# A change to a kernel

A Trainium2 kernel in raw Bass. Each change is traced through the code before it is run; then its result is given, and at the end why.

## The inputs

From the reference program:

~~~python
kernel_name = 'mk_gnn_preln_d2_gnn_r16_206b36'
~~~

The reference program's inputs, by name, type and shape:

~~~text
x: float32 [6250, 128]
src: int32 [200000]
dst: int32 [200000]
edge_attr_16: float32 [200000, 16]
L0_gnn_W1l: float32 [256, 128]
L0_gnn_W1r: float32 [256, 128]
L0_gnn_b1: float32 [256]
L0_gnn_W2l: float32 [128, 256]
L0_gnn_W2r: float32 [128, 256]
L0_gnn_b2: float32 [128]
L0_gnn_gamma: float32 [128]
L0_gnn_beta: float32 [128]
L1_gnn_W: float32 [128, 128]
L1_gnn_W_edge: float32 [16, 128]
L1_gnn_att_src: float32 [4, 32]
L1_gnn_att_dst: float32 [4, 32]
L1_gnn_att_edge: float32 [4, 32]
L1_gnn_bias: float32 [128]
~~~

## The kernel

This version passes the check below. Parts that the changes do not touch are left out, as marked.

~~~python
from contextlib import ExitStack
import concourse.bass as bass
import numpy as np
from concourse import mybir
from concourse.alu_op_type import AluOpType as ALU
F32 = mybir.dt.float32
I32 = mybir.dt.int32
BF16 = mybir.dt.bfloat16
I16 = mybir.dt.int16
ACT = mybir.ActivationFunctionType
AX = mybir.AxisListType
DVE_ONLY = (mybir.EngineType.DVE,)
P = 128
N_NODES, D = 6250, 128
N_EDGES, D_EDGE = 200000, 16
D_HID = 256
HEADS, C_HEAD = 4, 32
N_BLK = -(-N_NODES // P)
QUAD = 4
NB = -(-N_BLK // QUAD) * QUAD
TAIL = N_NODES - (N_BLK - 1) * P
J = 15
TRI = 3
NT = J // TRI
MAX_CHUNKS = (N_EDGES + N_BLK * (P - 1)) // P
N_GRP = 2 * -(-MAX_CHUNKS // (2 * J))
KC = -(-N_GRP * J // P)
NK = KC * P
# ... lines 29 to 31 left out
HW = C_HEAD + 1
XW = HEADS * HW
MW = XW + 2 * HEADS
BIG = float(2.0 ** 100)
EPS = 1e-5
SLOPE = 0.2
EP, ES = 125, 32
E_STEPS = N_EDGES // (EP * ES)
assert E_STEPS * EP * ES == N_EDGES and 2 * E_STEPS <= N_GRP
def hold(eng, semaphore, value):
    eng.wait_ge(semaphore, value)
    eng.nop(nofuse=True)
class Chain:
    def __init__(self, eng, semaphore, i=None, per=0):
        self.eng, self.semaphore, self.i, self.per, self.n = eng, semaphore, i, per, 0
    def count(self):
        return self.n if self.i is None else self.i * self.per + self.n
    def link(self, ins, alone=False):
        ins.then_inc(self.semaphore, 1)
        self.n += 1
        if alone:
            hold(self.eng, self.semaphore, self.count())
        else:
            self.eng.wait_ge(self.semaphore, self.count())
    def end(self):
        assert self.i is None or self.n == self.per, (self.n, self.per)
def build(nc, x, src, dst, edge_attr, W1l, W1r, b1, W2l, W2r, b2, gamma, beta,
          W, W_edge, att_src, att_dst, att_edge, bias, out, dbg=None, stop=99):
    with ExitStack() as top:
        stages = []
        def sb(name, shape, dt=F32, at=top):
            return at.enter_context(nc.sbuf_tensor(f"{name}_{len(stages)}", shape, dt))
        def ps(name, shape, at):
            return at.enter_context(nc.psum_tensor(f"{name}_{len(stages)}", shape, F32))
        def sem(name, at):
            return at.enter_context(nc.semaphore(f"{name}_{len(stages)}"))
        src_pad = nc.dram_tensor("src_pad", [E_PAD], I32).ap()
        dst_pad = nc.dram_tensor("dst_pad", [E_PAD], I32).ap()
# ... lines 70 to 75 stand in the diff
        ADST = sb("ADST", [P, NB, HEADS])
        SRC = sb("SRC", [P, NK], I32)
# ... lines 78 to 84 stand in the diff
        ident = sb("ident", [P, P])
        rowi = sb("rowi", [P, P])
        coli = sb("coli", [P, 1])
        ones = sb("ones", [P, P])
# ... lines 89 to 102 left out
        def prepare(at, block):
# ... lines 104 to 111 left out
            s_d = sem("p_d", at)
            s_p = sem("p_p", at)
# ... lines 114 to 126 left out
            rows = sb("rows", [P, KC, P], I32, at)
# ... lines 128 to 150 left out
            GE = sb("GE", [P, NK], F32, at)
            BK = sb("BK", [P, NK], F32, at)
# ... lines 153 to 241 left out
            def _(dve):
                own = sem("p_own", at)
                n = [0]
                def link(ins):
                    n[0] += 1
                    ins.then_inc(own, 1)
                    dve.wait_ge(own, n[0])
                steps = [0]
                def step(ins=None):
                    steps[0] += 1
                    ins.then_inc(s_d, 1)
                    dve.wait_ge(s_d, steps[0])
# ... lines 254 to 275 left out
                dve.wait_ge(s_p, 1)
# ... lines 277 to 285 left out
                dve.wait_ge(s_p, 2)
# ... lines 287 to 290 left out
                dve.wait_ge(s_p, 3)
# ... lines 292 to 295 left out
                dve.wait_ge(s_p, 4)
                step(dve.tensor_copy(dq[0:N_BLK, 0:1], psm[0:N_BLK, 3:4]))
                dve.wait_ge(s_p, 5)
                link(dve.tensor_tensor(ek[:], kpc[:], psm[:, 4:4 + 2 * KC:2], ALU.add))
                link(dve.tensor_scalar(ek[:], ek[:], float(N_EDGES), None, ALU.min))
                link(dve.tensor_copy(eki[:], ek[:]))
                link(dve.tensor_scalar(ek4i[:], ek[:], float(HEADS), None, ALU.mult))
                step(dve.tensor_scalar(ek1i[:], ek[:], 1.0, None, ALU.add))
# ... lines 304 to 310 stand in the diff
                    link(dve.tensor_copy(rowsf[:], rows_i[:]))
                    step(dve.tensor_copy(rowsf[:, 0, :], rows_i[:, 0, :]))
                    for i in range(NTURN):
                        w = min(4, KC - 4 * i) * P
                        dve.wait_ge(s_p, s0 + i)
# ... lines 316 to 350 left out
            def _(pe):
# ... lines 352 to 354 left out
                pe.matmul(psm[0:N_BLK, 1:2], eqd[0:N_BLK + 1, 0:N_BLK], start[0:N_BLK + 1, :],
                          start=True, stop=True).then_inc(s_p, 1)
                pe.wait_ge(s_d, 6)
                pe.matmul(psm[0:N_BLK, 2:3], lt[0:N_BLK, 0:N_BLK], nch[0:N_BLK, :],
                          start=True, stop=True).then_inc(s_p, 1)
                pe.wait_ge(s_d, 7)
                pe.matmul(psm[0:N_BLK, 3:4], equ[0:N_BLK, 0:N_BLK], q[0:N_BLK, :],
                          start=True, stop=True).then_inc(s_p, 1)
                pe.wait_ge(s_d, 8)
                for c in range(KC):
                    mm = pe.matmul(psm[:, 4 + 2 * c:6 + 2 * c], GE[0:N_BLK, c * P:(c + 1) * P], dq[0:N_BLK, :],
                                   start=True, stop=True)
                mm.then_inc(s_p, 1)
                for c in range(4):
                    mm = pe.matmul(psb[:, c, 0:NK // 4], ones[0:N_BLK, :], GE[0:N_BLK, c * NK // 4:(c + 1) * NK // 4],
                                   start=True, stop=True)
                mm.then_inc(s_p, 1)
                for t, s in enumerate((11, 13, 15)):
                    pe.wait_ge(s_d, s)
                    for i in range(NTURN):
                        if t * NTURN + i >= 2:
                            pe.wait_ge(s_e, t * NTURN + i - 1)
                        for c in range(4 * i, min(4 * i + 4, KC)):
                            mm = pe.transpose(pst[:, i % 2, (c % 4) * P:(c % 4) * P + P], rowsf[:, c, :], ident[:])
                        mm.then_inc(s_p, 1)
                pe.wait_ge(s_w, 16 * 21)
                pe.wait_ge(s_d, 10)
                for m in range(2):
                    pe.transpose(psb[:, 0, m * P:m * P + P], wl[:, m, :], ident[:])
                    pe.transpose(psb[:, 0, (2 + m) * P:(3 + m) * P], wr[:, m, :], ident[:])
                    pe.transpose(psb[:, 1, 2 * m * P:(2 * m + 1) * P], w2l[:, m * P:m * P + P], ident[:])
# ... lines 386 to 395 stand in the diff
            s_v = sem("n_v", at)
            s_a = sem("n_a", at)
            s_h = sem("n_h", at)
            s_t = sem("n_t", at)
            own = sem("n_own", at)
# ... lines 401 to 408 left out
            def _(sp):
                half = full // 2
                xb = x[0:full * P].rearrange("(b p) f -> p b f", p=P)
                sp.dma_start(X[:, 0:half, :], xb[:, 0:half, :]).then_inc(s_x, 16)
                sp.wait_ge(s_z, 1)
                sp.dma_start(X[0:TAIL, full, :], x[full * P:, :]).then_inc(s_x, 16)
# ... lines 415 to 418 left out
                sp.wait_ge(s_t, 16 * (NB // QUAD))
            @block.scalar
            def _(act):
                half = full // 2
                xb = x[0:full * P].rearrange("(b p) f -> p b f", p=P)
                act.dma_start(X[:, half:full, :], xb[:, half:, :]).then_inc(s_x, 16)
# ... lines 425 to 452 left out
        def gather_sums(table, edge_terms):
            def body(at, block):
# ... lines 455 to 461 left out
                idx = sb("idx", [P, 2, J], I32, at)
                G = sb("G", [P, 2, J, D + 1], F32, at)
                OH = sb("OH", [P, 2, J, P], F32, at)
# ... lines 465 to 524 left out
                def _(pe):
# ... lines 526 to 552 left out
                    if edge_terms:
                        pe.sem_inc(s_et, 2)
                        pe.sem_inc(s_eo, 1)
# ... lines 556 to 562 left out
                def _(dve):
                    def one_hot(g, u):
                        dve.wait_ge(s_m, g * NT + NT)
                        dve.tensor_tensor(OH[:, u], rowi[:, None, :].to_broadcast([P, J, P]),
                                          REL[:, bass.ds(g * J, J)][:, :, None].to_broadcast([P, J, P]),
                                          ALU.is_equal).then_inc(s_o, 1)
                    dve.memset(G[:, :, :, D:], 1.0).then_inc(s_one, 1)
                    dve.memset(ACC[:], 0.0).then_inc(s_one, 1)
                    dve.wait_ge(s_one, 2)
                    dve.sem_inc(s_c, 2)
                    dve.wait_ge(s_m, NT)
                    dve.tensor_tensor(OH[:, 0], rowi[:, None, :].to_broadcast([P, J, P]),
                                      REL[:, 0:J][:, :, None].to_broadcast([P, J, P]),
                                      ALU.is_equal).then_inc(s_o, 1)
                    with dve.Fori(0, N_GRP // 2) as i:
                        for u in range(2):
                            g = 2 * i + u
                            one_hot(g + 1, 1 - u)
                            c = Chain(dve, own, i, 2 * (J - NT))
                            c.n = u * (J - NT)
# ... lines 583 to 589 stand in the diff
                                a = ACC[:, bass.ds(blk[j % 8], 1), 0:D + 1]
                                k = (NT * u + j // TRI) % 2, (j % TRI) * MW
                                add = dve.tensor_tensor(a, psu[:, k[0], k[1]:k[1] + D + 1][:, None, :], a, ALU.add)
                                if j % TRI == TRI - 1:
                                    add.then_inc(s_c, 1)
                                    dve.wait_ge(s_c, g * NT + j // TRI + 3)
# ... lines 596 to 599 left out
        def hidden(at, block):
            PAIR = 2
# ... lines 602 to 606 left out
            s_p = sem("d_p", at)
            s_h = sem("d_h", at)
            s_o = sem("d_o", at)
            s_y = sem("d_y", at)
            s_b = sem("d_b", at)
            s_d = [sem(f"d_d{u}", at) for u in range(2)]
            s_r = sem("d_r", at)
            s_d = sem("d_d", at)
            s_f = sem("d_f", at)
# ... lines 616 to 618 left out
            own = sem("d_own", at)
            A2 = sb("A2", [P, 2, PAIR, D], F32, at)
            H2 = sb("H2", [P, 2, PAIR, D], F32, at)
            TT = sb("TT", [P, 2, 2 * PAIR * D], F32, at)
            HID = sb("HID", [P, 2, 2, PAIR * P], F32, at)
# ... lines 624 to 627 left out
            pt = ps("pt", [P, 2, 512], at)
# ... lines 629 to 658 left out
                def step(t, u, ahead=True, following=True):
                    if ahead:
                        hold(act, s_t, t + 1)
                        stage_h(t + 2, u)
                    if following:
                        act.wait_ge(s_t, t + 2)
                        act.wait_ge(s_p, t + 1)
                        act.copy(TT[:, 1 - u], pt[:, 1 - u]).then_inc(s_e, 1)
                    act.wait_ge(s_p, t + 2)
                    act.wait_ge(s_o, t + 1)
                    for m in range(2):
                        last = act.activation(HID[:, u, m], ph[:, u, m * 256:(m + 1) * 256], ACT.Relu,
                                              bias=b1c[:, m:m + 1])
                    last.then_inc(s_h, 1)
# ... lines 673 to 767 left out
        def second_norm(at, block):
            NQ = NB // QUAD
# ... lines 770 to 774 left out
            s_p = sem("s_p", at)
            s_x = sem("s_x", at)
            s_d = sem("s_d", at)
            own = sem("s_own", at)
# ... lines 779 to 783 left out
            V = sb("V", [P, 2, QUAD, D], F32, at)
            HT = sb("HT", [P, 2, QUAD * P], F32, at)
            pt = ps("pt", [P, 2, 512], at)
            pw = ps("pw", [P, 2, 2, 512], at)
            WA = XW + HEADS
            tab = x_tab.rearrange("(b p) f -> p b f", p=P)
            @block.sync
            def _(sp):
                with sp.Fori(0, NQ) as i:
# ... lines 793 to 799 stand in the diff
                        step(2 * i + u, u, i)
                step(NQ - 1, 0, NQ // 2)
            @block.scalar
            def _(act):
# ... lines 804 to 807 left out
                def products(q, u, i):
                    act.wait_ge(s_t, q + 1)
                    act.wait_ge(s_p, q + 1)
                    act.copy(HT[:, u], pt[:, u]).then_inc(s_e, 1)
                    act.wait_ge(s_p, q + 3)
# ... lines 813 to 818 left out
                    last.then_inc(s_x, 1)
                def step(q, u, i):
                    deviations(q, u, i)
                    products(q, u, i)
                quads(act, step)
            @block.tensor
            def _(pe):
                def step(q, u, i):
                    pe.wait_ge(s_h, q + 1)
                    pe.wait_ge(s_x, q + 1)
                    for n in range(QUAD):
                        mm = pe.transpose(pt[:, u, n * P:n * P + P], V[:, u, n], ident[:])
                    mm.then_inc(s_t, 1)
                    pe.wait_ge(s_e, q + 1)
                    for n in range(QUAD):
                        mm = pe.matmul(pw[:, u, n // 2, (n % 2) * WA:(n % 2 + 1) * WA], HT[:, u, n * P:n * P + P],
                                       WX[:], start=True, stop=True)
                    mm.then_inc(s_p, 1)
# ... lines 837 to 840 left out
            def _(dve):
                def step(q, u, i):
                    c = Chain(dve, own, q, 12)
                    quad = bass.ds(q * QUAD, QUAD)
                    wide = [P, QUAD, D]
                    def norm(n, t, blocks):
                        for b in range(QUAD):
                            last = dve.bn_stats(st[:, b, :], blocks(b))
                        c.link(last, alone=True)
                        for b in range(QUAD):
                            last = dve.bn_aggr(mv[:, b, :], st[:, b, :])
                        last.then_inc(s_v, 1)
                        dve.wait_ge(s_v, 2 * q + n + 1)
                        c.link(dve.tensor_tensor(t, blocks(None), mv[:, :, 0:1].to_broadcast(wide), ALU.subtract))
                        dve.wait_ge(s_a, 2 * q + n + 1)
                        c.link(dve.reciprocal(rs[:], sd[:]))
                    r = rs[:, :, None].to_broadcast(wide)
                    c.link(dve.tensor_tensor(U[:], ACC[:, quad, 0:D], RCNT[:, quad][:, :, None].to_broadcast(wide),
                                             ALU.mult))
                    c.link(dve.tensor_tensor(U[:], U[:], H[:, quad, 0:D], ALU.add), alone=True)
                    norm(0, U[:], lambda b: U[:] if b is None else U[:, b])
                    c.link(dve.tensor_tensor(U[:], U[:], r, ALU.mult))
                    c.link(dve.tensor_tensor(U[:], U[:], gam[:, None, :].to_broadcast(wide), ALU.mult))
                    c.link(dve.tensor_tensor(U[:], U[:], bet[:, None, :].to_broadcast(wide), ALU.add))
                    c.link(dve.tensor_tensor(X[:, quad, :], X[:, quad, :], U[:], ALU.add), alone=True)
                    norm(1, U[:], lambda b: X[:, quad] if b is None else X[:, bass.ds(q * QUAD + b, 1), :])
                    dve.wait_ge(s_x, q + 1)
                    dve.scalar_tensor_tensor(V[:, u], U[:], 0.0, r, ALU.max, ALU.mult).then_inc(s_h, 1)
                    dve.wait_ge(s_h, q + 1)
# ... lines 870 to 879 stand in the diff
            s_kb = sem("a_kb", at)
            s_kt = sem("a_kt", at)
            s_kc = sem("a_kc", at)
            s_mk = sem("a_mk", at)
            s_tr = sem("a_tr", at)
            s_te = sem("a_te", at)
            s_x = sem("a_x", at)
            s_l = sem("a_l", at)
            s_lt = sem("a_lt", at)
            s_cm = sem("a_cm", at)
            s_row = sem("a_row", at)
            s_cc = sem("a_cc", at)
            s_col = sem("a_col", at)
            s_r = sem("a_r", at)
            s_rt = sem("a_rt", at)
            s_fd = sem("a_fd", at)
            s_f = sem("a_f", at)
            s_fm = sem("a_fm", at)
            s_fx = sem("a_fx", at)
            s_dl = sem("a_dl", at)
            s_p = sem("a_p", at)
            s_ms = sem("a_ms", at)
# ... lines 902 to 912 stand in the diff
            KT = sb("KT", [R, P], F32, at)
            MS = sb("MS", [R, P + 1], F32, at)
            FS = sb("FS", [R, P], F32, at)
            LS = sb("LS", [R, P], F32, at)
            FW = sb("FW", [R, P], F32, at)
            CM = sb("CM", [R, P], F32, at)
            rows = sb("rows", [1, 2, HEADS, J], F32, at)
            wa = sb("wa", [1, HEADS, J], F32, at)
            wb = sb("wb", [1, HEADS, J], F32, at)
            cin = sb("cin", [1, HEADS, J], F32, at)
            cbk = sb("cbk", [1, HEADS, J], F32, at)
            aa = sb("aa", [1, HEADS, J], F32, at)
            ab = sb("ab", [1, HEADS, J], F32, at)
            last_m = sb("last_m", [1, HEADS], F32, at)
            f0 = sb("f0", [1, HEADS], F32, at)
            f1 = sb("f1", [1, HEADS], F32, at)
            pt = ps("pt", [P, 2, 512], at)
            pu = ps("pu", [P, 2, 512], at)
            px = ps("px", [P, 512], at)
            pl = ps("pl", [P, 512], at)
# ... lines 933 to 997 stand in the diff
                        mm = pe.matmul(px_l[:, :, j], OHT[:, j, :],
# ... lines 999 to 1136 stand in the diff
            own = sem("f_own", at)
            s_d = sem("f_d", at)
            s_m = sem("f_m", at)
            s_e = sem("f_e", at)
            s_o = sem("f_o", at)
            s_t = sem("f_t", at)
            shape = [P, NB, HEADS]
            sl = sb("sl", shape, F32, at)
            mr = sb("mr", shape, F32, at)
            mx = sb("mx", shape, F32, at)
            de = sb("de", [P, 2, NB, HEADS], F32, at)
# ... lines 1148 to 1153 stand in the diff
            def _(act):
                act.wait_ge(s_m, 1)
                act.activation(ex[:], de[:], ACT.Exp).then_inc(s_e, 1)
            @block.vector
            def _(dve):
# ... lines 1159 to 1166 left out
                dve.tensor_tensor(de[:, 0], mr[:], mx[:], ALU.subtract)
                dve.tensor_tensor(de[:, 1], sl[:], mx[:], ALU.subtract).then_inc(s_m, 1)
                dve.wait_ge(s_e, 1)
                c.link(dve.tensor_tensor(mx[:], Ah[:, :, :, C_HEAD], ex[:, 0], ALU.mult))
                c.link(dve.tensor_tensor(mx[:], mx[:], ex[:, 1], ALU.add))
# ... lines 1172 to 1177 stand in the diff
                    def by(n):
                        return ex[:, n, quad, :][:, :, :, None].to_broadcast([P, QUAD, HEADS, C_HEAD])
                    def heads(t):
                        return t.rearrange("p b (h c) -> p b h c", h=HEADS)
                    dve.tensor_tensor(heads(A[:]), Ah[:, quad, :, 0:C_HEAD], by(0), ALU.mult)
# ... lines 1183 to 1185 left out
                    c.link(dve.tensor_tensor(X[:, quad, :], X[:, quad, :], A[:], ALU.add))
                    dve.sem_inc(s_d, 1)
                    c.end()
            @block.sync
# ... lines 1190 to 1195 stand in the diff
                    sp.dma_start(o[:, quad, :], X[:, quad, :]).then_inc(s_t, 16)
                sp.wait_ge(s_d, NQ)
                sp.dma_start(out[full * P:, :], X[0:TAIL, full, :]).then_inc(s_t, 16)
                sp.wait_ge(s_t, 16 * (full // QUAD + 1))
        stage(finish)
def debug_out(nc, stage, sem, out, dbg, *ts):
    def body(at, block):
        s = sem("dbg", at)
        @block.sync
        def _(sp):
            for d, t in zip(dbg, ts):
                sp.dma_start(d, t).then_inc(s, 16)
            sp.wait_ge(s, 16*len(ts))
# ... lines 1209 to 1230 left out
~~~

## The check

Each version is built for the chip and then run in the instruction-level simulator with its race detector on. The run must end, and the outputs must be finite and agree with the reference within bounds. A version can fail by a data race, a semaphore race, a deadlock, NaN or inf, wrong values, a read of memory that it has not written, or a refusal by the build. The simulator fills memory that was never written with NaN and refuses most reads of bytes that still belong to an earlier tile.

## Change 1, to the kernel above

~~~diff
--- before.py
+++ after.py
@@ -70,6 +70,7 @@
         ae_tab = nc.dram_tensor("ae_tab", [N_EDGES * HEADS + 4 * P * HEADS], F32).ap()
         h_tab = nc.dram_tensor("h_tab", [NB * P, D], F32).ap()
         y_tab = nc.dram_tensor("y_tab", [NB * P, D], F32).ap()
+        x_keep = nc.dram_tensor("x_keep", [P, NB, D], F32).ap()
         x_tab = nc.dram_tensor("x_tab", [NB * P, XW], F32).ap()
         RCNT = sb("RCNT", [P, NB])
         NOEDGE = sb("NOEDGE", [P, NB])
@@ -78,7 +79,7 @@
         REL = sb("REL", [P, NK], BF16)
         KEY = sb("KEY", [P, NK])
         LAST = sb("LAST", [P, NK], BF16)
-        BLK = sb("BLK", [1, N_GRP + 1, 16], I16)
+        BLK = sb("BLK", [1, N_GRP + 2, 16], I16)
         LINK = sb("LINK", [1, NK])
         WHOLE = sb("WHOLE", [1, NK])
         ek4i = sb("ek4i", [P, KC], I32)
@@ -304,7 +305,7 @@
                 dve.wait_ge(s_p, 6)
                 step(dve.tensor_scalar(BK[:].rearrange("p (b k) -> p b k", b=4),
                                        psb[:, :, 0:NK // 4], -1.0, float(P), ALU.add, ALU.mult))
-                link(dve.tensor_scalar(BLK[:, 0:N_GRP, 0:J], BK[0:1, 0:N_GRP * J].rearrange("o (g j) -> o g j", j=J),
+                link(dve.tensor_scalar(BLK[:, 1:N_GRP + 1, 0:J], BK[0:1, 0:N_GRP * J].rearrange("o (g j) -> o g j", j=J),
                                        1.0 / P, None, ALU.mult))
                 def turn(rows_i, s_rows_in, evacuate, s0):
                     dve.wait_ge(s_rows_in, 16 * KC)
@@ -386,10 +387,11 @@
                     mm = pe.transpose(psb[:, 1, (2 * m + 1) * P:(2 * m + 2) * P], w2r[:, m * P:m * P + P], ident[:])
                 mm.then_inc(s_p, 1)
         stage(prepare)
-        X = sb("X", [P, NB, D])
         H = sb("H", [P, NB, XW])
         ACC = sb("ACC", [P, NB, MW])
         AE = sb("AE", [P, HEADS, NK])
+        XS = ExitStack()
+        X = sb("X", [P, NB, D], F32, XS)
         def first_norm(at, block):
             s_x = sem("n_x", at)
             s_z = sem("n_z", at)
@@ -583,7 +585,7 @@
                             for j in range(J):
                                 if j % 8 == 0:
                                     _, blk = nc.values_load_multi_w_load_instructions(
-                                        BLK[0:1, bass.ds(g, 1), j:j + 8], engines=DVE_ONLY,
+                                        BLK[0:1, bass.ds(g + 1, 1), j:j + 8], engines=DVE_ONLY,
                                         min_val=0, max_val=NB - 1)
                                 if j % TRI == 0:
                                     dve.wait_ge(s_m, g * NT + j // TRI + 1 + 2 * NT)
@@ -793,7 +795,8 @@
                     sp.wait_ge(s_x, i + 3)
                     quad = bass.ds(i * QUAD, QUAD)
                     sp.dma_start(tab[:, quad, :], H[:, quad, :]).then_inc(s_d, 16)
-                sp.wait_ge(s_d, 16 * NQ)
+                    sp.dma_start(x_keep[:, quad, :], X[:, quad, :]).then_inc(s_d, 16)
+                sp.wait_ge(s_d, 32 * NQ)
             def quads(eng, step):
                 with eng.Fori(0, NQ // 2) as i:
                     for u in range(2):
@@ -870,10 +873,13 @@
                     c.end()
                 quads(dve, step)
         stage(second_norm)
+        XS.close()
         def attention(at, block):
             R = J * HEADS
+            UN = 6
+            assert N_GRP % UN == 0
             s_i = sem("a_i", at)
-            s_g = [sem(f"a_g{u}", at) for u in range(2)]
+            s_g = [sem(f"a_g{u}", at) for u in range(3)]
             s_o = sem("a_o", at)
             s_m = sem("a_m", at)
             s_c = sem("a_c", at)
@@ -902,11 +908,11 @@
             s_mp = sem("a_mp", at)
             s_one = sem("a_one", at)
             own = sem("a_own", at)
-            idx = sb("idx", [P, 2, J], I32, at)
-            G = sb("G", [P, 2, J, XW], F32, at)
-            OH = sb("OH", [P, 2, J, P], F32, at)
+            idx = sb("idx", [P, 3, J], I32, at)
+            G = sb("G", [P, 3, J, XW], F32, at)
+            OH = sb("OH", [P, 3, J, P], F32, at)
             OHT = sb("OHT", [P, J, P], F32, at)
-            MSG = sb("MSG", [P, J, MW], F32, at)
+            MSG = sb("MSG", [P, 2, J, MW], F32, at)
             KB = sb("KB", [P, HEADS, J], F32, at)
             L = sb("L", [P, HEADS, J], F32, at)
             PR = sb("PR", [P, HEADS, J], F32, at)
@@ -933,65 +939,76 @@
             pk = ps("pk", [P, 512], at)
             pc = ps("pc", [P, 512], at)
             px_l = px[:, 0:R].rearrange("p (h j) -> p h j", h=HEADS)
+            pm = pc[:, 192:192 + R].rearrange("p (h j) -> p h j", h=HEADS)
             pf = pl[:, 256:256 + HEADS]
             NF = -(-J // 4)
             def jh(t):
                 return t.rearrange("p h j -> p j h")
+            def steps(eng, body):
+                with eng.Fori(0, N_GRP // UN) as i:
+                    for u in range(UN):
+                        body(i, u, UN * i + u)
             @block.gpsimd
             def _(pool):
-                with pool.Fori(0, N_GRP // 2) as i:
-                    for u in range(2):
-                        g = 2 * i + u
-                        pool.wait_ge(s_i, g + 1)
-                        hold(pool, s_m, g * NT + NT)
-                        for j in range(J):
-                            pool.indirect_dma_start(
-                                G[:, u, j, :], None, x_tab, bass.IndirectOffsetOnAxis(
-                                    ap=idx[:, u, j:j + 1], axis=0)).then_inc(s_g[u], 16)
+                def step(i, u, g):
+                    pool.wait_ge(s_i, g + 1)
+                    hold(pool, s_ms, g + 1)
+                    for j in range(J):
+                        pool.indirect_dma_start(
+                            G[:, u % 3, j, :], None, x_tab, bass.IndirectOffsetOnAxis(
+                                ap=idx[:, u % 3, j:j + 1], axis=0)).then_inc(s_g[u % 3], 16)
+                steps(pool, step)
             @block.scalar
             def _(act):
-                def ahead(g, u):
+                def keys(g):
                     act.copy(KB[:], KEY[:, bass.ds(g * J, J)][:, None, :].to_broadcast([P, HEADS, J])
                              ).then_inc(s_kb, 1)
                     act.wait_ge(s_kt, g + 1)
                     act.wait_ge(s_mk, g + 1)
                     act.copy(KT[:], pk[0:R, 0:P]).then_inc(s_kc, 1)
+                def turned(g):
                     act.wait_ge(s_x, g + 1)
                     for n in range(NF):
                         w = min(4, J - 4 * n)
                         act.wait_ge(s_tr, g * NF + n + 1)
                         act.copy(OHT[:, 4 * n:4 * n + w, :].rearrange("p a b -> p (a b)"), pt[:, n % 2, 0:w * P]
                                  ).then_inc(s_te, 1)
-                act.copy(idx[:, 0, :], SRC[:, 0:J]).then_inc(s_i, 1)
-                ahead(0, 0)
-                with act.Fori(0, N_GRP // 2) as i:
-                    for u in range(2):
-                        g = 2 * i + u
-                        act.wait_ge(s_m, g * NT + 2 * NT)
-                        act.copy(idx[:, 1 - u, :], SRC[:, bass.ds(g * J + J, J)]).then_inc(s_i, 1)
-                        act.copy(MSG[:, :, XW + HEADS:], jh(AE[:, :, bass.ds(g * J, J)]))
-                        act.wait_ge(s_fd, g + 1)
-                        act.activation(f1[:], f0[:], ACT.Exp).then_inc(s_f, 1)
-                        act.wait_ge(s_dl, g + 1)
-                        act.activation(PR[:], L[:], ACT.Exp).then_inc(s_p, 1)
-                        act.wait_ge(s_p, g + 1)
-                        act.copy(MSG[:, :, C_HEAD:XW:HW], jh(PR[:])).then_inc(s_mp, 1)
-                        ahead(g + 1, 1 - u)
+                for n in range(2):
+                    act.copy(idx[:, n, :], SRC[:, n * J:(n + 1) * J]).then_inc(s_i, 1)
+                keys(0)
+                turned(0)
+                def step(i, u, g):
+                    act.wait_ge(s_ms, g + 3)
+                    act.copy(idx[:, (u + 2) % 3, :], SRC[:, bass.ds((g + 2) * J, J)]).then_inc(s_i, 1)
+                    act.copy(MSG[:, u % 2, :, XW + HEADS:], jh(AE[:, :, bass.ds(g * J, J)]))
+                    keys(g + 1)
+                    turned(g + 1)
+                    act.wait_ge(s_fd, g + 1)
+                    act.activation(f1[:], f0[:], ACT.Exp).then_inc(s_f, 1)
+                    act.wait_ge(s_dl, g + 1)
+                    act.activation(PR[:], L[:], ACT.Exp).then_inc(s_p, 1)
+                    act.wait_ge(s_p, g + 1)
+                    act.copy(MSG[:, u % 2, :, C_HEAD:XW:HW], jh(PR[:])).then_inc(s_mp, 1)
+                steps(act, step)
             @block.tensor
             def _(pe):
-                def ahead(g, u):
+                def turn_keys(g):
                     hold(pe, s_kb, g + 1)
                     pe.transpose(pk[0:R, 0:P], KB[:].rearrange("p h j -> p (h j)"), ident[:]).then_inc(s_kt, 1)
-                    pe.wait_ge(s_o, g + 1)
-                    for n in range(NF):
+                def turn_one_hot(g, u, banks):
+                    for n in banks:
+                        if n == 0:
+                            pe.wait_ge(s_o, g + 1)
                         pe.wait_ge(s_te, g * NF + n + 1)
                         for j in range(4 * n, min(4 * n + 4, J)):
-                            mm = pe.transpose(pt[:, n % 2, (j % 4) * P:(j % 4 + 1) * P], OH[:, u, j, :], ident[:])
+                            mm = pe.transpose(pt[:, n % 2, (j % 4) * P:(j % 4 + 1) * P], OH[:, u % 3, j, :], ident[:])
                         mm.then_inc(s_tr, 1)
+                def spread(g):
+                    pe.wait_ge(s_l, g + 1)
                     for j in range(J):
                         if j % 8 == 0:
                             _, blk = nc.values_load_multi_w_load_instructions(
-                                BLK[0:1, bass.ds(g, 1), j:j + 8], engines=(mybir.EngineType.PE,),
+                                BLK[0:1, bass.ds(g + 1, 1), j:j + 8], engines=(mybir.EngineType.PE,),
                                 min_val=0, max_val=NB - 1)
                         if j % 4 == 0:
                             pe.wait_ge(s_te, g * NF + j // 4 + 3)
@@ -999,138 +1016,164 @@
                                        ADST[:, bass.ds(blk[j % 8], 1), :].rearrange("p a h -> p (a h)"),
                                        start=True, stop=True)
                     mm.then_inc(s_x, 1)
-                pe.sem_inc(s_m, 2 * NT)
+                def sums(g, u, banks):
+                    for t in banks:
+                        pe.wait_ge(s_c, (g + 1) * NT + t + 1)
+                        for j in range(TRI * t, TRI * t + TRI):
+                            k = (NT * (u + 1) + t) % 2, (j % TRI) * MW
+                            mm = pe.matmul(pu[:, k[0], k[1]:k[1] + MW], OH[:, u % 3, j, :], MSG[:, u % 2, j, :],
+                                           start=True, stop=True)
+                        mm.then_inc(s_m, 1)
                 pe.sem_inc(s_x, 1)
-                ahead(0, 0)
-                with pe.Fori(0, N_GRP // 2) as i:
-                    for u in range(2):
-                        g = 2 * i + u
-                        hold(pe, s_l, g + 1)
-                        pe.transpose(pl[0:R, 0:P], L[:].rearrange("p h j -> p (h j)"), ident[:]).then_inc(s_lt, 1)
-                        hold(pe, s_cm, g + 1)
-                        pe.matmul(pc[0:1, 0:R], CM[:, 0:1], ident[0:R, 0:R], start=True, stop=True)
-                        pe.matmul(pc[0:1, R:2 * R], CM[:, P - 1:P], ident[0:R, 0:R],
-                                  start=True, stop=True).then_inc(s_row, 1)
-                        pe.wait_ge(s_cc, g + 1)
-                        pe.matmul(pc[0:R, 128:129], cin[:].rearrange("o h j -> o (h j)"), ones[0:1, 0:1],
-                                  start=True, stop=True)
-                        pe.matmul(pc[0:R, 129:130], cbk[:].rearrange("o h j -> o (h j)"), ones[0:1, 0:1],
-                                  start=True, stop=True).then_inc(s_col, 1)
-                        hold(pe, s_r, g + 1)
-                        pe.transpose(pc[:, 192:192 + R], CM[:], ident[0:R, 0:R]).then_inc(s_rt, 1)
-                        pe.wait_ge(s_fm, g + 1)
-                        pe.matmul(pf, OH[0:1, u, 0, :], f1[:], start=True, stop=True).then_inc(s_fx, 1)
-                        ahead(g + 1, 1 - u)
-                        pe.wait_ge(s_ms, g + 1)
-                        pe.wait_ge(s_mp, g + 1)
-                        for t in range(NT):
-                            pe.wait_ge(s_c, g * NT + t + 1)
-                            for j in range(TRI * t, TRI * t + TRI):
-                                k = (NT * u + t) % 2, (j % TRI) * MW
-                                mm = pe.matmul(pu[:, k[0], k[1]:k[1] + MW], OH[:, u, j, :], MSG[:, j, :],
-                                               start=True, stop=True)
-                            mm.then_inc(s_m, 1)
+                turn_keys(0)
+                turn_one_hot(0, 0, range(NF))
+                spread(0)
+                pe.wait_ge(s_one, 1)
+                def step(i, u, g):
+                    pe.wait_ge(s_ms, g + 3)
+                    pe.wait_ge(s_mp, g + 1)
+                    sums(g - 1, u - 1, (0, 1))
+                    hold(pe, s_l, g + 2)
+                    pe.transpose(pl[0:R, 0:P], L[:].rearrange("p h j -> p (h j)"), ident[:]).then_inc(s_lt, 1)
+                    turn_keys(g + 1)
+                    turn_one_hot(g + 1, u + 1, (0, 1))
+                    sums(g - 1, u - 1, (2,))
+                    hold(pe, s_cm, g + 1)
+                    pe.matmul(pc[0:1, 0:R], CM[:, 0:1], ident[0:R, 0:R], start=True, stop=True)
+                    pe.matmul(pc[0:1, R:2 * R], CM[:, P - 1:P], ident[0:R, 0:R],
+                              start=True, stop=True).then_inc(s_row, 1)
+                    turn_one_hot(g + 1, u + 1, range(2, NF))
+                    sums(g - 1, u - 1, (3,))
+                    pe.wait_ge(s_cc, g + 1)
+                    pe.matmul(pc[0:R, 128:129], cin[:].rearrange("o h j -> o (h j)"), ones[0:1, 0:1],
+                              start=True, stop=True)
+                    pe.matmul(pc[0:R, 129:130], cbk[:].rearrange("o h j -> o (h j)"), ones[0:1, 0:1],
+                              start=True, stop=True).then_inc(s_col, 1)
+                    sums(g - 1, u - 1, (4,))
+                    hold(pe, s_r, g + 1)
+                    pe.transpose(pc[:, 192:192 + R], CM[:], ident[0:R, 0:R]).then_inc(s_rt, 1)
+                    pe.wait_ge(s_fm, g + 1)
+                    pe.matmul(pf, OH[0:1, u % 3, 0, :], f1[:], start=True, stop=True).then_inc(s_fx, 1)
+                    spread(g + 1)
+                steps(pe, step)
+                pe.wait_ge(s_ms, N_GRP + 3)
+                pe.wait_ge(s_mp, N_GRP + 1)
+                sums(N_GRP - 1, UN - 1, range(NT))
             @block.vector
             def _(dve):
                 def one_hot(g, u):
-                    dve.tensor_tensor(OH[:, u], rowi[:, None, :].to_broadcast([P, J, P]),
+                    dve.tensor_tensor(OH[:, u % 3], rowi[:, None, :].to_broadcast([P, J, P]),
                                       REL[:, bass.ds(g * J, J)][:, :, None].to_broadcast([P, J, P]),
                                       ALU.is_equal).then_inc(s_o, 1)
+                def masks(g):
+                    dve.wait_ge(s_kc, g + 1)
+                    dve.tensor_tensor(MS[:, 1:P], KT[:, 0:P - 1], KT[:, 1:P], ALU.subtract)
+                    dve.tensor_scalar(FS[:], KT[:], KT[:, 0:1], -1.0, ALU.subtract, ALU.mult)
+                    dve.tensor_scalar(LS[:], KT[:], KT[:, P - 1:P], None, ALU.subtract).then_inc(s_mk, 1)
+                def sums(c, g, u, banks):
+                    for t in banks:
+                        for j in range(TRI * t, TRI * t + TRI):
+                            if j == 0 or j == 8:
+                                _, blk[j:j + 8] = nc.values_load_multi_w_load_instructions(
+                                    BLK[0:1, bass.ds(g + 1, 1), j:j + 8], engines=DVE_ONLY,
+                                    min_val=0, max_val=NB - 1)
+                            if j % TRI == 0:
+                                dve.wait_ge(s_m, (g + 1) * NT + t + 1)
+                            a = ACC[:, bass.ds(blk[j], 1), :]
+                            k = (NT * (u + 1) + t) % 2, (j % TRI) * MW
+                            add = dve.tensor_tensor(a, pu[:, k[0], k[1]:k[1] + MW][:, None, :], a, ALU.add)
+                            if j % TRI == TRI - 1:
+                                add.then_inc(s_c, 1)
+                                dve.wait_ge(s_c, (g + 1) * NT + t + 3)
+                            else:
+                                c.link(add)
                 c0 = Chain(dve, s_one)
                 dve.memset(MS[:], -BIG)
                 dve.memset(last_m[:], -BIG)
                 dve.memset(aa[:], -BIG)
                 dve.memset(ab[:], -BIG)
                 dve.memset(wb[:], -BIG)
-                c0.link(dve.memset(ACC[:], 0.0))
+                dve.memset(OH[:, 2], 0.0)
+                dve.memset(MSG[:], 0.0)
+                dve.memset(ACC[:], 0.0).then_inc(s_one, 1)
+                dve.wait_ge(s_one, 1)
                 dve.sem_inc(s_c, 2)
                 dve.sem_inc(s_te, 2)
                 dve.sem_inc(s_mk, 1)
+                dve.sem_inc(s_l, 1)
+                dve.sem_inc(s_ms, 3)
+                dve.sem_inc(s_mp, 1)
                 one_hot(0, 0)
-                n_own = 11 + J - NT
-                with dve.Fori(0, N_GRP // 2) as i:
-                    for u in range(2):
-                        g = 2 * i + u
-                        c = Chain(dve, own, i, 2 * n_own)
-                        c.n = u * n_own
-                        dve.wait_ge(s_m, g * NT + 2 * NT)
-                        one_hot(g + 1, 1 - u)
-                        dve.wait_ge(s_kc, g + 1)
-                        dve.tensor_tensor(MS[:, 1:P], KT[:, 0:P - 1], KT[:, 1:P], ALU.subtract)
-                        dve.tensor_scalar(FS[:], KT[:], KT[:, 0:1], -1.0, ALU.subtract, ALU.mult)
-                        dve.tensor_scalar(LS[:], KT[:], KT[:, P - 1:P], None, ALU.subtract).then_inc(s_mk, 1)
-                        dve.wait_ge(s_g[u], 16 * J * (i + 1))
-                        a_src = G[:, u, :, C_HEAD:XW:HW].rearrange("p j h -> p h j")
-                        c.link(dve.tensor_tensor(L[:], a_src, AE[:, :, bass.ds(g * J, J)], ALU.add))
-                        dve.wait_ge(s_x, g + 2)
-                        c.link(dve.tensor_tensor(L[:], L[:], px_l, ALU.add))
-                        dve.scalar_tensor_tensor(L[:], L[:], SLOPE, L[:], ALU.mult, ALU.max).then_inc(s_l, 1)
-                        dve.wait_ge(s_lt, g + 1)
-                        c.link(dve.tensor_tensor_scan(FW[:], MS[:, 0:P], pl[0:R, 0:P], -BIG, ALU.add, ALU.max))
-                        dve.tensor_tensor_scan(CM[:, ::-1], MS[:, P:0:-1], FW[:, ::-1], -BIG,
-                                               ALU.add, ALU.max).then_inc(s_cm, 1)
-                        dve.tensor_tensor(aa[:, :, 1:], WHOLE[:, bass.ds(g * J, J - 1)][:, None, :].to_broadcast([1, HEADS, J - 1]),
-                                          LINK[:, bass.ds(g * J + 1, J - 1)][:, None, :].to_broadcast([1, HEADS, J - 1]), ALU.add)
-                        dve.tensor_tensor(ab[:, :, 0:J - 1], WHOLE[:, bass.ds(g * J + 1, J - 1)][:, None, :].to_broadcast([1, HEADS, J - 1]),
-                                          LINK[:, bass.ds(g * J + 1, J - 1)][:, None, :].to_broadcast([1, HEADS, J - 1]), ALU.add)
-                        c.link(dve.tensor_tensor(wa[:, :, 0:1], last_m[:, :, None],
-                                                 LINK[:, bass.ds(g * J, 1)][:, None, :].to_broadcast([1, HEADS, 1]), ALU.add))
-                        dve.wait_ge(s_row, g + 1)
-                        c.link(dve.tensor_copy(rows[:].rearrange("o a h j -> o (a h j)"), pc[0:1, 0:2 * R]))
-                        dve.tensor_tensor(wa[:, :, 1:], rows[:, 1, :, 0:J - 1],
-                                          LINK[:, bass.ds(g * J + 1, J - 1)][:, None, :].to_broadcast([1, HEADS, J - 1]), ALU.add)
-                        c.link(dve.tensor_tensor(wb[:, :, 0:J - 1], rows[:, 0, :, 1:],
-                                                 LINK[:, bass.ds(g * J + 1, J - 1)][:, None, :].to_broadcast([1, HEADS, J - 1]), ALU.add))
-                        flat = "o h j -> o (h j)"
-                        dve.tensor_tensor_scan(cin[:].rearrange(flat), aa[:].rearrange(flat), wa[:].rearrange(flat),
-                                               -BIG, ALU.add, ALU.max)
-                        dve.tensor_tensor_scan(cbk[:].rearrange(flat)[:, ::-1], ab[:].rearrange(flat)[:, ::-1],
-                                               wb[:].rearrange(flat)[:, ::-1], -BIG, ALU.add, ALU.max).then_inc(s_cc, 1)
-                        dve.wait_ge(s_cc, g + 1)
-                        dve.scalar_tensor_tensor(last_m[:], cin[:, :, J - 1], WHOLE[:, bass.ds(g * J + J - 1, 1)],
-                                                 rows[:, 1, :, J - 1], ALU.add, ALU.max)
-                        c.link(dve.scalar_tensor_tensor(f0[:], cbk[:, :, 0], WHOLE[:, bass.ds(g * J, 1)],
-                                                        rows[:, 0, :, 0], ALU.add, ALU.max))
-                        c.link(dve.tensor_tensor(f0[:], f0[:], cin[:, :, 0], ALU.max))
-                        dve.tensor_tensor(f0[:], cin[:, :, 0], f0[:], ALU.subtract).then_inc(s_fd, 1)
-                        dve.wait_ge(s_col, g + 1)
-                        c.link(dve.scalar_tensor_tensor(CM[:], FS[:], pc[0:R, 128:129], CM[:], ALU.add, ALU.max))
-                        dve.scalar_tensor_tensor(CM[:], LS[:], pc[0:R, 129:130], CM[:], ALU.add, ALU.max).then_inc(s_r, 1)
-                        dve.wait_ge(s_f, g + 1)
-                        dve.tensor_scalar(f1[:], f1[:], -1.0, None, ALU.add).then_inc(s_fm, 1)
-                        dve.wait_ge(s_rt, g + 1)
-                        pm = pc[:, 192:192 + R].rearrange("p (h j) -> p h j", h=HEADS)
-                        dve.tensor_tensor(L[:], L[:], pm, ALU.subtract).then_inc(s_dl, 1)
-                        c.link(dve.tensor_tensor(MSG[:, :, XW:XW + HEADS], jh(pm),
-                                                 LAST[:, bass.ds(g * J, J)][:, :, None].to_broadcast([P, J, HEADS]),
-                                                 ALU.mult))
-                        dve.wait_ge(s_p, g + 1)
-                        x_l = "p j (h c) -> p j h c"
-                        dve.tensor_tensor(MSG[:, :, 0:XW].rearrange(x_l, h=HEADS)[:, :, :, 0:C_HEAD],
-                                          G[:, u].rearrange(x_l, h=HEADS)[:, :, :, 0:C_HEAD],
-                                          jh(PR[:])[:, :, :, None].to_broadcast([P, J, HEADS, C_HEAD]),
-                                          ALU.mult).then_inc(s_ms, 1)
-                        for j in range(J):
-                            if j % 8 == 0:
-                                _, blk = nc.values_load_multi_w_load_instructions(
-                                    BLK[0:1, bass.ds(g, 1), j:j + 8], engines=DVE_ONLY,
-                                    min_val=0, max_val=NB - 1)
-                            if j == 0:
-                                dve.wait_ge(s_fx, g + 1)
-                                a = ACC[:, bass.ds(blk[0], 1), 0:XW].rearrange("p a (h c) -> p (a h) c", h=HEADS)
-                                c.link(dve.scalar_tensor_tensor(a, pf[:, :, None].to_broadcast([P, HEADS, HW]), 1.0, a,
-                                                                ALU.add, ALU.mult))
-                            if j % TRI == 0:
-                                dve.wait_ge(s_m, g * NT + j // TRI + 1 + 2 * NT)
-                            a = ACC[:, bass.ds(blk[j % 8], 1), :]
-                            k = (NT * u + j // TRI) % 2, (j % TRI) * MW
-                            add = dve.tensor_tensor(a, pu[:, k[0], k[1]:k[1] + MW][:, None, :], a, ALU.add)
-                            if j % TRI == TRI - 1:
-                                add.then_inc(s_c, 1)
-                                dve.wait_ge(s_c, g * NT + j // TRI + 3)
-                            else:
-                                c.link(add)
-                        assert c.n == (u + 1) * n_own
+                one_hot(1, 1)
+                masks(0)
+                blk = [None] * 16
+                n_own = 10 + J - NT
+                flat = "o h j -> o (h j)"
+                x_l = "p j (h c) -> p j h c"
+                def step(i, u, g):
+                    c = Chain(dve, own, i, UN * n_own)
+                    c.n = u * n_own
+                    def row(t, at_, n, k=HEADS):
+                        return t[:, bass.ds(g * J + at_, n)][:, None, :].to_broadcast([1, k, n])
+                    dve.wait_ge(s_g[u % 3], 16 * J * (2 * i + u // 3 + 1))
+                    a_src = G[:, u % 3, :, C_HEAD:XW:HW].rearrange("p j h -> p h j")
+                    c.link(dve.tensor_tensor(L[:], a_src, AE[:, :, bass.ds(g * J, J)], ALU.add))
+                    dve.wait_ge(s_x, g + 2)
+                    c.link(dve.tensor_tensor(L[:], L[:], px_l, ALU.add))
+                    dve.scalar_tensor_tensor(L[:], L[:], SLOPE, L[:], ALU.mult, ALU.max).then_inc(s_l, 1)
+                    sums(c, g - 1, u - 1, (0, 1))
+                    dve.wait_ge(s_lt, g + 1)
+                    c.link(dve.tensor_tensor_scan(FW[:], MS[:, 0:P], pl[0:R, 0:P], -BIG, ALU.add, ALU.max))
+                    dve.tensor_tensor_scan(CM[:, ::-1], MS[:, P:0:-1], FW[:, ::-1], -BIG,
+                                           ALU.add, ALU.max).then_inc(s_cm, 1)
+                    dve.tensor_tensor(aa[:, :, 1:], row(WHOLE, 0, J - 1), row(LINK, 1, J - 1), ALU.add)
+                    dve.tensor_tensor(ab[:, :, 0:J - 1], row(WHOLE, 1, J - 1), row(LINK, 1, J - 1), ALU.add)
+                    dve.tensor_tensor(wa[:, :, 0:1], last_m[:, :, None], row(LINK, 0, 1), ALU.add)
+                    sums(c, g - 1, u - 1, (2,))
+                    dve.wait_ge(s_row, g + 1)
+                    c.link(dve.tensor_copy(rows[:].rearrange("o a h j -> o (a h j)"), pc[0:1, 0:2 * R]))
+                    dve.tensor_tensor(wa[:, :, 1:], rows[:, 1, :, 0:J - 1], row(LINK, 1, J - 1), ALU.add)
+                    c.link(dve.tensor_tensor(wb[:, :, 0:J - 1], rows[:, 0, :, 1:], row(LINK, 1, J - 1), ALU.add))
+                    dve.tensor_tensor_scan(cin[:].rearrange(flat), aa[:].rearrange(flat), wa[:].rearrange(flat),
+                                           -BIG, ALU.add, ALU.max)
+                    dve.tensor_tensor_scan(cbk[:].rearrange(flat)[:, ::-1], ab[:].rearrange(flat)[:, ::-1],
+                                           wb[:].rearrange(flat)[:, ::-1], -BIG, ALU.add, ALU.max).then_inc(s_cc, 1)
+                    dve.wait_ge(s_cc, g + 1)
+                    dve.scalar_tensor_tensor(last_m[:], cin[:, :, J - 1], WHOLE[:, bass.ds(g * J + J - 1, 1)],
+                                             rows[:, 1, :, J - 1], ALU.add, ALU.max)
+                    c.link(dve.scalar_tensor_tensor(f0[:], cbk[:, :, 0], WHOLE[:, bass.ds(g * J, 1)],
+                                                    rows[:, 0, :, 0], ALU.add, ALU.max))
+                    c.link(dve.tensor_tensor(f0[:], f0[:], cin[:, :, 0], ALU.max))
+                    dve.tensor_tensor(f0[:], cin[:, :, 0], f0[:], ALU.subtract).then_inc(s_fd, 1)
+                    sums(c, g - 1, u - 1, (3,))
+                    dve.wait_ge(s_col, g + 1)
+                    c.link(dve.scalar_tensor_tensor(CM[:], FS[:], pc[0:R, 128:129], CM[:], ALU.add, ALU.max))
+                    dve.scalar_tensor_tensor(CM[:], LS[:], pc[0:R, 129:130], CM[:], ALU.add, ALU.max).then_inc(s_r, 1)
+                    dve.wait_ge(s_f, g + 1)
+                    dve.tensor_scalar(f1[:], f1[:], -1.0, None, ALU.add).then_inc(s_fm, 1)
+                    sums(c, g - 1, u - 1, (4,))
+                    dve.wait_ge(s_rt, g + 1)
+                    dve.tensor_tensor(L[:], L[:], pm, ALU.subtract).then_inc(s_dl, 1)
+                    c.link(dve.tensor_tensor(MSG[:, u % 2, :, XW:XW + HEADS], jh(pm),
+                                             LAST[:, bass.ds(g * J, J)][:, :, None].to_broadcast([P, J, HEADS]),
+                                             ALU.mult))
+                    masks(g + 1)
+                    _, b0 = nc.values_load_multi_w_load_instructions(
+                        BLK[0:1, bass.ds(g + 1, 1), 0:1], engines=DVE_ONLY, min_val=0, max_val=NB - 1)
+                    dve.wait_ge(s_fx, g + 1)
+                    a = ACC[:, bass.ds(b0[0], 1), 0:XW].rearrange("p a (h c) -> p (a h) c", h=HEADS)
+                    c.link(dve.scalar_tensor_tensor(a, pf[:, :, None].to_broadcast([P, HEADS, HW]), 1.0, a,
+                                                    ALU.add, ALU.mult))
+                    dve.wait_ge(s_p, g + 1)
+                    dve.tensor_tensor(MSG[:, u % 2, :, 0:XW].rearrange(x_l, h=HEADS)[:, :, :, 0:C_HEAD],
+                                      G[:, u % 3].rearrange(x_l, h=HEADS)[:, :, :, 0:C_HEAD],
+                                      jh(PR[:])[:, :, :, None].to_broadcast([P, J, HEADS, C_HEAD]),
+                                      ALU.mult).then_inc(s_ms, 1)
+                    one_hot(g + 2, u + 2)
+                    assert c.n == (u + 1) * n_own, (c.n, n_own)
+                steps(dve, step)
+                c = Chain(dve, own, N_GRP // UN, UN * n_own)
+                sums(c, N_GRP - 1, UN - 1, range(NT))
         stage(attention)
         def finish(at, block):
             NQ = NB // QUAD
@@ -1148,6 +1191,8 @@
             ex = sb("ex", [P, 2, NB, HEADS], F32, at)
             A = sb("A", [P, QUAD, D], F32, at)
             B = sb("B", [P, QUAD, D], F32, at)
+            X = sb("X", [P, NB, D], F32, at)
+            s_x = sem("f_x", at)
             Hh = H[:].rearrange("p b (h c) -> p b h c", h=HEADS)
             Ah = ACC[:, :, 0:XW].rearrange("p b (h c) -> p b h c", h=HEADS)
             @block.scalar
@@ -1172,6 +1217,7 @@
                 c.link(dve.reciprocal(mx[:], mx[:]))
                 dve.tensor_tensor(ex[:, 0], ex[:, 0], mx[:], ALU.mult)
                 c.link(dve.tensor_tensor(ex[:, 1], ex[:, 1], mx[:], ALU.mult), alone=True)
+                dve.wait_ge(s_x, 16)
                 with dve.Fori(0, NQ) as i:
                     c = Chain(dve, own, i, 4)
                     quad = bass.ds(i * QUAD, QUAD)
@@ -1190,6 +1236,7 @@
             def _(sp):
                 full = N_BLK - 1
                 o = out[0:full * P].rearrange("(b p) f -> p b f", p=P)
+                sp.dma_start(X[:], x_keep).then_inc(s_x, 16)
                 with sp.Fori(0, full // QUAD) as i:
                     sp.wait_ge(s_d, i + 1)
                     quad = bass.ds(i * QUAD, QUAD)
~~~

### Trace

1. Hunks in order.
   - New DRAM `x_keep`.
   - `BLK` grows to `N_GRP + 2` rows, and its contents move up one row; `gather_sums` reads row `g + 1`.
   - `X` moves to its own stack `XS`.
   - `second_norm` also stores `X` on `s_d`, final wait `32 * NQ`. `XS.close()` follows.
   - Attention: unroll 6, three `s_g`, three slots of `idx`/`G`/`OH`, two of `MSG`. The sums of group g-1 run inside step g, on banks of `pu` with `s_c`/`s_m`. `s_ms`, `s_mp`, `s_l` are pre-incremented. `keys`, `turned`, `masks` and `spread` are split.
   - `finish` allocates a fresh `X`, loads it from `x_keep`, and waits on new `s_x`.

2. Sizes. MAX_CHUNKS = 206223 // 128 = 1611, N_GRP = 2*54 = 108, KC = 13, NK = 1664, NB = 52. 108 % 6 == 0, so 18 trips. The furthest column is g+2 = 109: 1635..1649, inside NK for SRC and REL. `keys(108)` reads 1620..1634. `spread(108)` reads BLK row 109, the last of 110.

3. Who fills BLK rows 0 and 109, and column 15? Rows 1..108, columns 0..14 come from the shifted write. The initialising line is not printed. The old code already read column 15 of each row and row 108 without a write in the printed lines, so some hidden fill exists; whether it covers row 0 by its extent is not shown. A whole-tile fill would give block 0 for both ends.

4. Space. XW = 132, MW = 140. Growth is G 7920, OH 7680, MSG 8400, idx 60: 24060 bytes. `XS.close()` frees 52*128*4 = 26624. `XS` is the newest outer allocation, so stack order holds. In `finish` the same 26624 returns after the attention tiles are gone.

5. Is X final when stored? SP waits `s_x, i + 3`. The ACT increment for quad i follows PE `s_p`, which follows DVE `s_h`, which follows the linked add into `X[:, quad, :]`. The last trip waits 15 = 13 + 2, as before. Two DMAs share `s_d`, but the only printed wait is for the complete sum 416, so no partial count can mislead it. The DMA page's warning about shared semaphores concerns intermediate values. In `finish`, the load increments `s_x` by 16, and DVE waits 16 before its loop; output DMAs follow `s_d`. Both X names resolve locally.

6. Gathers. Pool holds `s_ms >= g + 1`. DVE seeds 3 and step k raises it to k+4. For g = 0,1,2 the seed suffices; g = 3 needs 4, step 0's last read of G slot 0. DVE waits `16*J*(2*i + u//3 + 1)`: g = 0 gives 240, g = 3 gives 480, g = 6 gives 720 on slot 0, which are its first, second and third uses. Group g+3 is not issued before that wait passed, so increments do not mix. idx: ACT writes slot (g+2)%3 after `s_ms >= g+3`, meaning step g-1 saw its gathers land. The slot of g-1 is the one reused. `s_i` for group k is k+1.

7. First trip of PE and DVE sums. `sums(-1, -1)` uses OH slot 2 and MSG slot 1, both memset before `s_one`; PE waits `s_one`. `s_c` needs 1 and 2, seeded 2. DVE waits `s_m` 1 and 2, adds zeros. Bank for set n = (g+1)*5+t is n % 2 on both sides; six steps make 30 sets, so parity repeats across trips. PE set n needs `s_c >= n+1`, so set n-2 is drained. The final `sums(107, 5)` starts at 540, bank 0. Width 3*140 = 420 fits one bank.

8. Interleaving, could it lock? DVE gives `s_l` = 2, does sets 0 and 1, waits `s_lt`. PE did sets 0,1 before `hold(s_l, 2)`, then transposes L. `turn_keys(1)` needs ACT's KB copy, which needs only seeded `s_ms`. `turn_one_hot` 0,1 need `s_te` 5 and 6; seed 2 plus turned(0)'s 4 gives 6. PE set 2 needs `s_c` 3, already given by DVE. Then cm, row; n = 2 needs `s_te` 7 from ACT, whose `keys(1)` has `s_mk` 2 from `masks(0)` and `s_kt` 2. Set 3 needs set 1, set 4 needs set 2; both precede. Then cc, col, r, rt, fm, fx, spread. DVE's `masks(1)` needs `s_kc` 2, given before ACT waits `s_fd`. No cycle appears, and a middle trip shifts all counts alike.

9. MSG slot reuse. ACT at step g writes slot g%2 after step g-1 ended; DVE there had waited for every `s_m` of group g-2, the last reader. DVE's own write is later still. PE reads MSG of g-1 after `s_ms >= g+3` and `s_mp >= g+1`: both writers done. `s_mp` has two incrementers, but ACT's first comes after `s_dl`, hence after PE's own wait for 1 and after DVE's seed.

10. OH slot reuse. `one_hot(g+2)` overwrites slot (g-1)%3 after `sums(c, g-1, …, (4,))` waited all five `s_m` counts. The `pf` and transpose readers are older. At g = 0 it overwrites slot 2 after the dummy sums.

11. PSUM. `px`: `spread(g+1)` waits `s_l >= g+2`, after DVE linked its px read. `pc`: the row matmuls of step g+1 follow `s_ms`, after both pm reads; column matmuls follow the rows copy. `pl`: `pf` is written after FW's scan, and the next L transpose follows the linked pf read. `pk`: `turn_keys(g+1)` follows `s_l >= g+2`, issued after masks(g) saw `s_kc`. `pt`: `s_te` keeps PE two banks behind ACT. OHT: `turned(g+1)` waits `s_x >= g+2`, the end of spread(g).

12. Small tiles. KT is rewritten after `s_mk >= g+2`, i.e. masks(g). MS, FS, LS are rewritten by masks(g+1) after `s_row` and `s_rt`, beyond their readers. Their reads in step g+1 follow a linked later DVE op. PR and f1 are rewritten by ACT after the `s_ms` wait, which follows DVE's reads and `s_fx`. The first `wa` part lost its link, but `sums` (2,) and the rows copy supply later ones before the scan.

13. Chain count. Links: L two, FW, rows, wb, f0 two, CM, MSG, ACC scale = 10; sums give 10. That equals `n_own` = 20, and the tail chain starts at 18*120. ACC scaling for g comes after all sums of g-1 and before those of g: the old arithmetic order.

14. Registers: `blk` holds 16 values across a step, plus `b0`; indices 9..14 come from the load at j = 8 in bank 2. The capacity of the register file is not shown, nor is the treatment of `g - 1` at i = 0, where `g + 1` returns to 0. These remain build risks only.

15. Weighing. No race, cycle or wrong index was found. The riskiest new access is the dummy sum through BLK row 0 (hidden fill) with MSG slot 1 and OH slot 2, closed for the tiles by `pe.wait_ge(s_one, 1)`. The forecast is a pass, with residual risk in the hidden fill and in register use.

Verdict before the run: it passes the check (chance of passing: 80 in 100).

### Result

The version passed the check.

## Why change 1 passed

A near version failed with a data race:

~~~text
RaceCondition: Single-core race (core 0)
READ(MSG_7) without proper synchronization with prior op WRITE(MSG_7) which is DVE instruction #4181, but this READ is only synchronized with DVE instructions through #4180.
Prior Instruction I-7279 : DVE TensorTensor out=[dt.float32@MSG_7_set+132:[[4200, 128], [140, 15], [1, 4]]] in=[dt.float32@pc_7_set+192:[[512, 128], [1, 15], [15, 4]], dt.bfloat16@LAST_0_set:R[DVE_tmp_7282][[1664, 128], [1, 15], [0, 4]]] op=AluOpType.mult  update:S[a_own_7]++1
[cut]
~~~

From that version to this one:

~~~diff
--- before.py
+++ after.py
@@ -1031,5 +1031,5 @@
                 pe.wait_ge(s_one, 1)
                 def step(i, u, g):
-                    pe.wait_ge(s_ms, g + 2)
+                    pe.wait_ge(s_ms, g + 3)
                     pe.wait_ge(s_mp, g + 1)
                     sums(g - 1, u - 1, (0, 1))
@@ -1057,5 +1057,5 @@
                     spread(g + 1)
                 steps(pe, step)
-                pe.wait_ge(s_ms, N_GRP + 2)
+                pe.wait_ge(s_ms, N_GRP + 3)
                 pe.wait_ge(s_mp, N_GRP + 1)
                 sums(N_GRP - 1, UN - 1, range(NT))
~~~

The tightest place is the delayed `sums(g - 1, u - 1, …)`, where PE reads `MSG` written in step g-1.

DVE seeds `s_ms` with 3. Only the last MSG product of each step increments it, so step g-1 leaves g+3. `pe.wait_ge(s_ms, g + 3)` therefore waits for that product. The linked product into columns `XW:XW + HEADS` is waited for by DVE earlier in the same step, so it is covered too. After the loop the count is 3 + 108 = 111, which is `N_GRP + 3`.

The near version waited for g+2, which step g-2 already supplies. Its other wait, `s_mp >= g + 1`, covers ACT's copy of step g-1. That copy follows `s_dl`, which DVE raises at the subtraction directly before the `MSG[:, u % 2, :, XW:XW + HEADS]` write. The message fits: PE was synchronized through #4180, likely that subtraction, and I-7279, #4181, writes `MSG_7_set+132` from `pc` and `LAST`. The message names only the WRITE; the reader is likely a matmul in `sums`. By the code, the later product into the 32 channel columns per head was uncovered as well.

The deciding rule comes from the code's counts: a seeded semaphore that each step raises once must be waited at seed plus the completed steps that the consumer needs.

The trace in hindsight. The forecast was right. Step 9 decided it, on step 6's count "step k raises it to k+4": PE reads the MSG of g-1 only after `s_ms >= g+3` and `s_mp >= g+1`. No step's conclusion is found false; only step 11's wording on `pt` is turned round, since `s_te` lets PE run at most two banks ahead of ACT's copies. Step 3 rested on a left-out fill of `BLK`, and step 5 on the unprinted seed of the `s_x` in `second_norm`. Step 14 left the register file and the index `g - 1` at the first trip open. The pass settles these for the build and the simulator, not for a chip.

To carry over. When a consumer is moved one iteration behind its producer and the semaphore is seeded and raised once per step, recount the wait as seed plus the finished steps that the consumer needs. Check that it covers the producer's last write, since a second semaphore may order only the writes before its own increment.
